# A change to a kernel

A Trainium2 kernel in raw Bass. Each change is traced through the code before it is run; then its result is given, and at the end why.

## The inputs

From the reference program:

~~~python
kernel_name = 'mk_lm_tower_d1_tok_ids512_r4_37d9fa'
~~~

The reference program's inputs, by name, type and shape:

~~~text
x: int32 [8, 1024]
L0_tok_emb_2: float32 [25000, 128]
L0_tok_emb_3: float32 [25000, 128]
L0_tok_emb_4: float32 [25000, 128]
L0_tok_proj_w: float32 [128, 384]
L0_tok_proj_b: float32 [128]
L0_attn_dw: float32 [128, 128, 3]
L0_attn_db: float32 [128]
L0_attn_wq_cr: float32 [128, 128]
L0_attn_bq_cr: float32 [128]
L0_attn_wk_cr: float32 [128, 128]
L0_attn_bk_cr: float32 [128]
L0_attn_wv_cr: float32 [128, 128]
L0_attn_bv_cr: float32 [128]
L0_attn_ln_cr_g: float32 [128]
L0_attn_ln_cr_b: float32 [128]
L0_attn_wq_d: float32 [128, 128]
L0_attn_bq_d: float32 [128]
L0_attn_wk_d: float32 [128, 128]
L0_attn_bk_d: float32 [128]
L0_attn_wv_d: float32 [128, 128]
L0_attn_bv_d: float32 [128]
L0_attn_ln_d_g: float32 [128]
L0_attn_ln_d_b: float32 [128]
L0_attn_wq_c: float32 [128, 128]
L0_attn_bq_c: float32 [128]
L0_attn_wk_c: float32 [128, 128]
L0_attn_bk_c: float32 [128]
L0_attn_wv_c: float32 [128, 128]
L0_attn_bv_c: float32 [128]
L0_attn_ln_c_g: float32 [128]
L0_attn_ln_c_b: float32 [128]
L0_attn_temp: float32 []
L0_attn_gw: float32 [3, 384]
L0_attn_gb: float32 [3]
L0_ffn_W_router: float32 [128, 32]
L0_ffn_b_router: float32 [32]
L0_ffn_W_up: float32 [8, 128, 341]
L0_ffn_b_up: float32 [8, 341]
L0_ffn_W_down: float32 [32, 341, 128]
L0_ffn_b_down: float32 [32, 128]
~~~

## The kernel

This version passes the check below. Parts that the changes do not touch are left out, as marked.

~~~python
from contextlib import ExitStack
import concourse.bass as bass
from concourse import mybir
ALU = mybir.AluOpType
ACT = mybir.ActivationFunctionType
AX_X = mybir.AxisListType.X
F32 = mybir.dt.float32
F32R = mybir.dt.float32r
BF16 = mybir.dt.bfloat16
I32 = mybir.dt.int32
F16 = mybir.dt.float16
B, S, C = 8, 1024, 128
P = 128
NT = S // P
TOK = B * S
TT = TOK // P
VOCAB = 25000
SD = S // 2
XODD = SD + 2
NE, GROUP = 32, 4
NG = NE // GROUP
DFF = 341
FC = 3
FP = (DFF + 1) // FC
TOPK = TOK // NE
HALVES = TOPK // P
LN_EPS = 1e-5
NORM_EPS = 1e-8
SCALE = 1.0 / float(C) ** 0.5
VW = 132
XW = C + NE
BR = 3
UNITS = NT * BR
CHUNKS = P // NE
SPLIT = 1152
EARLY = 5
STEP = 7
BITS = 30
WCOL, _at = {}, 0
for _name, _width in (("conv", 3 * C), ("q_cr", C), ("k_cr", C), ("q_d", C), ("k_d", C), ("qk_c", 2 * C),
                      ("v_cr", VW), ("v_d", VW), ("v_c", VW)):
    WCOL[_name] = (_at, _at + _width)
    _at += _width
WSPLIT = _at
for _name, _width in (("v_nat", 3 * C), ("proj", 3 * C), ("router", NE)):
    WCOL[_name] = (_at, _at + _width)
    _at += _width
WALL = _at
COL = dict(db=0, bq_cr=1, bk_cr=2, bq_d=3, bk_d=4, ln_g=5, ln_b=8, bv=11, gw=14)
NCOL = 23
ROW, _at = {}, 0
for _name, _width in (("proj_b", C), ("bqk_c", 2 * C), ("bv", 3 * C), ("ln_g", 3 * C), ("ln_b", 3 * C),
                      ("b_router", NE), ("gb", 3), ("temp", 1)):
    ROW[_name] = (_at, _at + _width)
    _at += _width
NROW = _at
CON, _at = {}, 0
for _name, _width in (("ident", P), ("same", P), ("upto", P), ("after", P), ("below", P), ("slot", TOPK),
                      ("slotcol", HALVES), ("slotmid", HALVES)):
    CON[_name] = (_at, _at + _width)
    _at += _width
NCON = _at
NEAR = 2 * P
WHO = dict(gram="av", xT="av", qk_raw="v", down="av", q_d="av", k_d="av", q_cr="av", k_cr="av", q_c="av", k_c="av",
           v_cr="v", v_dc="v", x2T="a", route="v", probT="a")
AHEAD_OF_LOOP = """gram0 gram1 gram2 gram3 gram4 gram5 gram6 xT0 k_d0 gram7 q_d0 qk_raw0 gram8 qk_raw1 q_cr0 v_dc0 v_dc1 v_dc2 v_dc3
    xT1 down0 k_d1 k_cr0 qk_raw2 qk_raw3 v_cr0 v_cr1"""
# ... lines 68 to 90 stand in the diff
PLACED = {}
for _b in range(B + 1):
    for _i, _line in enumerate(DRAIN if _b == B else LAST if _b == B - 1 else FIRST if _b == 0 else SECOND if _b == 1 else STEADY):
        for _where, _part in enumerate(_line.split("|")):
            _kept = [n for n in (named(word, _b) for word in _part.split()) if 0 <= n[1] < B]
            PLACED[_b * UNITS + _i, _where] = range(len(ITEMS), len(ITEMS) + len(_kept))
            ITEMS += _kept
AT = {item: k for k, item in enumerate(ITEMS)}
SLOT_OF = {ITEMS[k]: s for (s, _), ks in PLACED.items() for k in ks}
A_COUNT, V_COUNT = [0], [0]
for _name, _s, _j in ITEMS:
    A_COUNT.append(A_COUNT[-1] + ("a" in WHO[_name] and (_name, _j) != ("gram", NT)))
    V_COUNT.append(V_COUNT[-1] + ("v" in WHO[_name] and (_name, _j) != ("gram", 0)))
def a_done(*item):
    return A_COUNT[AT[item] + 1]
def v_done(*item):
    return V_COUNT[AT[item] + 1]
def routed(s, j):
    return range(*((0, 4), (4, 7 if s == B - 1 else 8), (7, 8))[j])
def items_at(s):
    return (*PLACED.get((s, 0), ()), *PLACED.get((s, 1), ()))
PARTS = NT * (2 * BR - 1)
def part(i, half=None):
    t, br = i // BR, i % BR
    return t * (2 * BR - 1) + max(2 * br - 1, 0) + ((1 if br else 0) if half is None else half) + 1
UNIT_LONG = 4.9
USED_AT = dict(first=1.5, half0=2.2, half1=2.6, second=4.8)
HELD = dict(item=2.7, half=1.7)
BEFORE, TURNED_ON, _last, _free = {}, {}, {BANK[k]: k for k in range(PRE)}, [0.0, 0.0, 0.0]
for k in range(4, PRE):
    BEFORE[k] = k - 4
for _s in range(N + TAIL):
    _turns = [(_s - 1, half) for half in range(2 if (_s - 1) % BR else 1)] if 0 <= _s - 1 < N else []
    _users = [(k, "first") for k in PLACED.get((_s, 0), ())] + [(_turn, f"half{_turn[1]}") for _turn in _turns]
    for _user, _where in _users + [(k, "second") for k in PLACED.get((_s, 1), ())]:
        _ring = min(range(3), key=lambda j: _free[j])
        _start = max(_s * UNIT_LONG + USED_AT[_where], _free[_ring])
        _free[_ring] = _start + HELD["item" if isinstance(_user, int) else "half"]
        BEFORE[_user] = _last[_ring]
        _last[_ring] = _user
        if isinstance(_user, int):
            BANK.append(_ring)
        else:
            TURNED_ON[_user] = _ring
def build_program(nc, x_tok, emb, weights, cols, rows, consts, cand_bits, w_up, b_up, w_down, out):
    table = nc.dram_tensor("token_table", (TOK, XW), F32, kind="Internal").ap()
    with ExitStack() as ctx:
        def sb(name, shape, dt=F32):
            return ctx.enter_context(nc.sbuf_tensor(name, shape, dt))
        def sem(name):
            return ctx.enter_context(nc.semaphore(name))
        attn = ExitStack()
        def asb(name, shape, dt=F32):
            return attn.enter_context(nc.sbuf_tensor(name, shape, dt))
        scores = ctx.enter_context(nc.psum_tensor("scores", [P, 4 * 512], F32))
        turned = ctx.enter_context(nc.psum_tensor("turned", [P, 2 * 512], F32))
        mixed = ctx.enter_context(nc.psum_tensor("mixed", [P, 2 * 512], F32))
        con = sb("con", [P, NEAR])
# ... lines 149 to 218 left out
        gate_r = asb("gate_r", [P, 2, 3])
# ... lines 220 to 269 left out
        gate_r_ok = sem("gate_r_ok")
        scale_ok = sem("scale_ok")
        u_ok = sem("u_ok")
        z_g = sem("z_g")
        h1_ok = sem("h1_ok")
# ... lines 275 to 292 left out
        def R(name):
            return row[:, ROW[name][0]:ROW[name][1]]
# ... lines 295 to 314 left out
        def _(sp):
# ... lines 316 to 326 left out
            for b in range(B):
                for half in range(2):
                    t = b * NT + half * 4
                    sp.wait_ge(h1_ok, t + 4)
# ... lines 331 to 334 left out
        def _(pe):
# ... lines 336 to 476 left out
            def score(n):
                b, i = divmod(n, UNITS)
                t, br = i // BR, i % BR
                if n >= 2:
                    pe.wait_ge(exped, n - 1)
                if t == 0:
                    pe.wait_ge(item_v, max(v_done(("q_cr", "q_d", "q_c")[br], b, 0),
                                           *(v_done(("k_cr", "k_d", "k_c")[br], b, half) for half in range(1 if br == 0 else 2))))
                if t == NT // 2:
                    pe.wait_ge(item_v, v_done(("q_cr", "q_d", "q_c")[br], b, 1))
                lhs = q_hi[br][:, t * P:(t + 1) * P], q_lo[br][:, t * P:(t + 1) * P]
                for half in range(1 if br == 0 else 2):
                    at = (n % 2) * S + half * 512
                    last = product(scores[:, at:at + 512], lhs, (k_hi[b % 2][br][:, half * 512:(half + 1) * 512],
                                                                 k_lo[b % 2][br][:, half * 512:(half + 1) * 512]))
# ... lines 492 to 500 left out
            def mix(n, half):
                b, i = divmod(n, UNITS)
                t, br = i // BR, i % BR
                pe.wait_ge(pT_ok, b * PARTS + part(i, half))
                if half == 0:
# ... lines 506 to 510 left out
                    if t == 0:
                        pe.wait_ge(item_v, max(v_done("v_cr", b, 1), v_done("v_cr", b, 0)) if br == 0 else
                                   max(v_done("v_dc", b, j) for j in range(NT)))
                last_half = half == (0 if br == 0 else 1)
                for j in range(half * 4, half * 4 + 4):
                    vals = v0[b % 2][:, j, :] if br == 0 else v12[b % 2][:, j, br - 1, :]
# ... lines 517 to 524 left out
            for s in range(N + TAIL):
                if s < N:
# ... lines 527 to 529 left out
                if 0 <= s - 1 < N:
                    turn(s - 1, 0)
                if 0 <= s - 1 < N and (s - 1) % BR:
                    turn(s - 1, 1)
                if 0 <= s - 2 < N:
                    mix(s - 2, 0)
                if 0 <= s - 2 < N and (s - 2) % BR:
# ... lines 537 to 540 left out
        def _(dve):
            def setup():
# ... lines 543 to 547 left out
                for i in range(BR):
                    step(dve.tensor_scalar(gate_w[:, 3 * i:3 * i + 3], col[:, COL["gw"] + 3 * i:COL["gw"] + 3 * i + 3],
                                           col[:, COL["ln_g"] + i:COL["ln_g"] + i + 1], None, ALU.mult))
# ... lines 551 to 560 left out
                step(dve.tensor_scalar(inv_temp[:], R("temp"), 0.01, None, ALU.max))
                for name in ("q_cr", "q_d"):
                    dve.tensor_scalar(W(name), W(name), SCALE, None, ALU.mult)
                    last = dve.tensor_scalar(col[:, COL["b" + name]:COL["b" + name] + 1],
                                             col[:, COL["b" + name]:COL["b" + name] + 1], SCALE, None, ALU.mult)
# ... lines 566 to 570 left out
                for i, name in enumerate(("v_cr", "v_d", "v_c")):
                    dve.tensor_reduce(v_mean[:, i:i + 1], W(name, 0, C), AX_X, ALU.add, negate=True)
                    last = dve.tensor_reduce(v_mean[:, BR + i:BR + i + 1], R("bv")[:, i * C:(i + 1) * C], AX_X, ALU.add,
# ... lines 574 to 576 left out
                step(dve.tensor_scalar(v_mean[:], v_mean[:], 1.0 / C, None, ALU.mult))
                dve.wait_ge(setup_v, 11)
                for i, name in enumerate(("v_cr", "v_d", "v_c")):
                    dve.tensor_scalar(W(name, 0, C), W(name, 0, C), v_mean[:, i:i + 1], None, ALU.add)
                    dve.tensor_scalar(bias_row[:, i * VW:i * VW + C], R("bv")[:, i * C:(i + 1) * C],
# ... lines 582 to 587 left out
                for m in range(2):
                    last = dve.tensor_tensor(logit9[:, m, :, BR:BR + 1], bank(3)[:, 0:3].unsqueeze(2), R("gb").unsqueeze(2), ALU.add)
# ... lines 590 to 594 left out
            def hashes():
# ... lines 596 to 602 left out
                def modulo(v, quot, quot_i):
                    step(dve.tensor_scalar(quot, v, 1.0 / VOCAB, None, ALU.mult))
                    step(dve.tensor_copy(quot_i, quot))
                    step(dve.tensor_copy(quot, quot_i))
                    step(dve.scalar_tensor_tensor(out=v, in0=quot, scalar=-float(VOCAB), in1=v,
                                                  op0=ALU.mult, op1=ALU.add))
                    step(dve.tensor_scalar(quot, v, 0.0, float(VOCAB), ALU.is_lt, ALU.mult))
                    step(dve.tensor_tensor(v, v, quot, ALU.add))
                    step(dve.tensor_scalar(quot, v, float(VOCAB), -float(VOCAB), ALU.is_ge, ALU.mult))
                    step(dve.tensor_tensor(v, v, quot, ALU.add))
                def longer(g, n):
                    step(dve.scalar_tensor_tensor(out=hashed[:, g, 0:n], in0=(hashed[:, g - 1, 0:n] if g else xw[:, 0:n]),
                                                  scalar=64.0, in1=xw[:, g + 1:g + 1 + n], op0=ALU.mult, op1=ALU.add))
# ... lines 616 to 638 left out
            def token(k, s, t):
# ... lines 640 to 642 left out
                if s >= 2:
                    dve.wait_ge(h1_ok, (s - 2) * NT + t + 1)
                at = h[:, (s % 2) * NT + t, :]
                dve.tensor_tensor(at, item_bank(k)[:, 3 * P:4 * P], R("proj_b"), ALU.add).then_inc(item_v, 1)
# ... lines 647 to 652 left out
            def cos_scale(s):
# ... lines 654 to 656 left out
                dve.tensor_scalar(inv_norm[:, 0:2 * NT:2], inv_norm[:, 0:2 * NT:2], inv_temp[:, 0:1], None,
                                  ALU.mult).then_inc(norm_v, 1)
                dve.wait_ge(norm_v, s * 2 + 2)
                for half in range(2):
                    part_qk = qk_raw[:, half * 4:half * 4 + 4, :].rearrange("p t (w c) -> p (t w) c", c=C)
                    dve.tensor_tensor(part_qk, part_qk, inv_norm[:, half * 8:half * 8 + 8].unsqueeze(2).to_broadcast([P, 8, C]),
                                      ALU.mult).then_inc(qk_ready, 1)
            def route_logits(k, s, j):
# ... lines 665 to 668 left out
                dve.tensor_tensor(r_log[:, 0:m, :], item_bank(k)[:, 0:m * NE].rearrange("p (t e) -> p t e", e=NE),
                                  R("b_router").unsqueeze(1).to_broadcast([P, m, NE]), ALU.add).then_inc(item_v, 1)
# ... lines 671 to 675 left out
            def route_probs(s, j):
# ... lines 677 to 683 left out
                dve.tensor_tensor(prob[:, s * NT + t0:s * NT + t0 + m, :], r_exp[:, 0:m, :], inverse, ALU.mult).then_inc(route_v, 1)
                dve.tensor_tensor(trow[:, t0:t0 + m, C:XW], r_exp[:, 0:m, :], inverse, ALU.mult).then_inc(prob_ok, 1)
            def evict(k):
# ... lines 687 to 691 left out
                    low(k, xT_half(xT_lo, j), by_parity(item_bank(k)), xT_half(xT_hi, j))
                elif name == "down":
                    low_bias(k, down_lo[:], item_bank(k), col[:, COL["db"]:COL["db"] + 1], down_hi[:])
                elif name in ("q_cr", "q_d"):
                    br = ("q_cr", "q_d").index(name)
                    low_bias(k, by_parity(q_lo[br][:, at]), from_parity(item_bank(k)), col[:, COL["b" + name]:COL["b" + name] + 1],
                             by_parity(q_hi[br][:, at]))
                elif name in ("k_cr", "k_d"):
                    br = ("k_cr", "k_d").index(name)
                    low_bias(k, k_lo[s % 2][br][:, at], item_bank(k), col[:, COL["b" + name]:COL["b" + name] + 1], k_hi[s % 2][br][:, at])
                elif name == "q_c":
                    low(k, by_parity(q_lo[2][:, at]), from_parity(item_bank(k)), by_parity(q_hi[2][:, at]))
                elif name == "k_c":
                    low(k, k_lo[s % 2][2][:, at], item_bank(k), k_hi[s % 2][2][:, at])
                elif name == "v_cr":
                    add_bias(k, v0[s % 2][:, 2 * j:2 * j + 2, :], item_bank(k)[:, 0:2 * VW].rearrange("p (t c) -> p t c", c=VW),
                             bias_row[:, 0:VW].unsqueeze(1).to_broadcast([P, 2, VW]))
                elif name == "v_dc":
                    add_bias(k, v12[s % 2][:, j, :, :].rearrange("p i c -> p (i c)"), item_bank(k)[:, 0:2 * VW], bias_row[:, VW:3 * VW])
                elif name == "qk_raw":
                    add_bias(k, qk_raw[:, 2 * j:2 * j + 2, :], item_bank(k).rearrange("p (t c) -> p t c", c=2 * C),
                             R("bqk_c").unsqueeze(1).to_broadcast([P, 2, 2 * C]))
                elif name == "route":
                    route_logits(k, s, j)
            def maxima(n):
                width = SD if n % BR == 0 else S
                dve.wait_ge(scored, n + 1)
                dve.tensor_reduce(neg_max[:, n % 4:n % 4 + 1], scores[:, (n % 2) * S:(n % 2) * S + width], AX_X,
                                  ALU.max, negate=True).then_inc(maxed, 1)
            def output(n):
                t, br = n // BR, n % BR
                dve.wait_ge(pv_done, n + 1)
                dve.tensor_copy(o[:, t % 4, br, :], mixed[:, 0:VW]).then_inc(o_ok, 1)
            def tile_stats(n):
                m = n % 2
                dve.wait_ge(o_ok, BR * n + BR)
                for br in range(BR):
                    last = dve.bn_stats(st[:, m, br, :], o[:, n % 4, br, 0:C])
                last.then_inc(o_stats, 1)
                dve.wait_ge(o_stats, n + 1)
                dve.nop(nofuse=True)
                for br in range(BR):
                    last = dve.bn_aggr(mv[:, m, br, :], st[:, m, br, :])
                last.then_inc(o_mv, 1)
            def tile_gate_logits(n):
                m = n % 2
                dve.wait_ge(rstd_ok, n + 1)
                dve.tensor_tensor(logit9[:, m, :, 0:BR], o[:, n % 4, :, C:C + 3].rearrange("p i g -> p g i"),
                                  rstd[:, m, :].unsqueeze(1).to_broadcast([P, 3, BR]), ALU.mult).then_inc(logit_c, 1)
                dve.wait_ge(logit_c, n * 2 + 1)
                dve.tensor_reduce(logit[:, m, :], logit9[:, m, :, :], AX_X, ALU.add).then_inc(logit_c, 1)
                dve.wait_ge(logit_c, n * 2 + 2)
                dve.tensor_reduce(logit_nm[:, m:m + 1], logit[:, m, :], AX_X, ALU.max, negate=True).then_inc(logit_ok, 1)
            def tile_gate(n):
                m = n % 2
                dve.wait_ge(gate_ok, n + 1)
                dve.reciprocal(gate_inv[:, m:m + 1], gate_sum[:, m:m + 1]).then_inc(gate_c, 1)
                dve.wait_ge(gate_c, n + 1)
# ... lines 750 to 763 stand in the diff
                dve.bn_stats(st2[:, m, :], h1[:, n % NT, :]).then_inc(st2_ok, 1)
                dve.wait_ge(st2_ok, n + 1)
                dve.nop(nofuse=True)
                dve.bn_aggr(mv2[:, m, :], st2[:, m, :]).then_inc(mv2_ok, 1)
            hashes()
            setup()
            for k in range(PRE):
                evict(k)
# ... lines 772 to 791 stand in the diff
                            route_probs(*ITEMS[k][1:])
                for k in items_at(s + 1):
                    name, seq, j = ITEMS[k]
                    if name == "k_c" and j == 0:
                        cos_scale(seq)
        @block.scalar
        def _(act):
            def high(k, dst, src, bias=0.0):
                act.wait_ge(item_full, k + 1)
                act.activation(dst, src, ACT.Identity, bias=bias).then_inc(item_a, 1)
            def gram_copy(k, t):
                act.wait_ge(item_full, k + 1)
                src, dst = item_bank(k)[:, 0:3 * P].rearrange("p (g t) -> p g t", t=P), gramT_of(t)
                for g0, g1, at in (((0, 2, slice(1, P)), (2, 3, slice(2, P))) if t == 0 else
                                   ((0, 1, slice(0, P)), (1, 3, slice(0, P - 1))) if t == NT - 1 else
                                   ((0, 3, slice(0, P)),)):
                    last = act.activation(dst[:, g0:g1, at], src[:, g0:g1, at], ACT.Identity)
                last.then_inc(item_a, 1)
            def norm_squares(s, i):
                act.wait_ge(item_v, v_done("qk_raw", s, i))
                for t in (2 * i, 2 * i + 1):
                    for which in range(2):
                        last = act.activation(square[:, t, which * C:(which + 1) * C], qk_raw[:, t, which * C:(which + 1) * C],
                                              ACT.Square, accum_out=norm[:, 2 * t + which:2 * t + which + 1])
                    last.then_inc(sq_ready, 1)
            def evict(k):
                name, s, j = ITEMS[k]
                at = slice(j * 512, j * 512 + 512)
                if name == "gram" and j < NT:
                    gram_copy(k, j)
                elif name == "xT":
                    high(k, xT_half(xT_hi, j), by_parity(item_bank(k)))
                elif name == "down":
                    high(k, down_hi[:], item_bank(k), col[:, COL["db"]:COL["db"] + 1])
                elif name in ("q_cr", "q_d"):
                    high(k, by_parity(q_hi[("q_cr", "q_d").index(name)][:, at]), from_parity(item_bank(k)), col[:, COL["b" + name]:COL["b" + name] + 1])
                elif name in ("k_cr", "k_d"):
                    high(k, k_hi[s % 2][("k_cr", "k_d").index(name)][:, at], item_bank(k), col[:, COL["b" + name]:COL["b" + name] + 1])
                elif name == "q_c":
                    high(k, by_parity(q_hi[2][:, at]), from_parity(item_bank(k)))
                elif name == "k_c":
                    high(k, k_hi[s % 2][2][:, at], item_bank(k))
                elif name == "x2T":
                    tiles = routed(s, j)
                    act.wait_ge(item_full, k + 1)
                    act.activation(x2T[:, tiles[0] % 4 * P:(tiles[-1] % 4 + 1) * P], item_bank(k)[:, 0:len(tiles) * P],
                                   ACT.Identity).then_inc(item_a, 1)
                elif name == "probT":
                    m = min(512, (TT // CHUNKS - 1) * P - j * 512)
                    act.wait_ge(item_full, k + 1)
                    act.wait_ge(pv_done, (B - 1) * UNITS)
                    act.activation(probT[:, j * 512:j * 512 + m], item_bank(k)[:, 0:m], ACT.Identity).then_inc(item_a, 1)
            def route_exp(s, j):
                m = len(routed(s, j))
                act.wait_ge(route_v, (s * 2 + j) * 5 + 2)
                act.activation(r_exp[:, 0:m, :], r_sub[:, 0:m, :], ACT.Exp).then_inc(route_e, 1)
            def tile_gate_exp(n):
                m = n % 2
                act.wait_ge(logit_ok, n + 1)
                act.activation(gate_e[:, m, :], logit[:, m, :], ACT.Exp, bias=logit_nm[:, m:m + 1],
                               accum_out=gate_sum[:, m:m + 1]).then_inc(gate_ok, 1)
            def exponent(n):
                t, br = n // BR, n % BR
                b, i = divmod(n, UNITS)
                width = SD if br == 0 else S
                act.wait_ge(maxed, n + 1)
                if n >= 2:
                    act.wait_ge(turn_done, (n - 2) // UNITS * PARTS + part((n - 2) % UNITS))
                act.activation(probs[:, n % 2, 0:width], scores[:, (n % 2) * S:(n % 2) * S + width], ACT.Exp,
                               bias=neg_max[:, n % 4:n % 4 + 1],
                               accum_out=exp_sum[:, t % 4, br:br + 1]).then_inc(exped, 1)
            def keep_turned(n, half):
                b, i = divmod(n, UNITS)
                if n >= 2 and half == 0:
                    act.wait_ge(pv_done, n - 1)
                act.wait_ge(turn_done, b * PARTS + part(i, half))
                act.activation(pT[:, n % 2, half * 512:half * 512 + 512], shared_bank(TURNED_ON[n, half]), ACT.Identity).then_inc(pT_ok, 1)
            def normalise(s, half):
                act.wait_ge(ln1_rstd, s * 2 + half + 1)
                for t in range(half * 4, half * 4 + 4):
                    act.activation(xn[:, t, :], h[:, (s % 2) * NT + t, :], ACT.Identity, bias=shift1[:, t:t + 1],
                                   scale=rstd1[:, t:t + 1]).then_inc(x_ready, 1)
            def tile_x2(n):
                m, t, b = n % 2, n % NT, n // NT
                if t % 4 == 0 and b > 0:
                    act.wait_ge(row_stored[t // 4], b * 16)
                act.wait_ge(rstd2_ok, n + 1)
                act.activation(trow[:, t, 0:C], h1[:, t, :], ACT.Identity, bias=shift2[:, m:m + 1],
                               scale=rstd2[:, m:m + 1]).then_inc(x2_ok, 1)
            act.wait_ge(loaded, 64)
            act.wait_ge(weights_ready, 1)
            for k in range(PRE):
                evict(k)
                if ITEMS[k] == ("gram", 0, 6):
                    normalise(0, 0)
                if ITEMS[k] == ("q_cr", 0, 0):
                    normalise(0, 1)
                if ITEMS[k][0] == "qk_raw":
                    norm_squares(0, ITEMS[k][2])
            for s in range(N + TAIL):
                for k in PLACED.get((s - 1, 1), ()):
                    evict(k)
                if s % BR == 1 and 0 <= s - 7 < N:
                    tile_gate_exp((s - 7) // BR)
                for where in range(2):
# ... lines 897 to 904 stand in the diff
                    keep_turned(s - 1, 0)
                if s < N:
                    exponent(s)
                if 0 <= s - 1 < N and (s - 1) % BR:
                    keep_turned(s - 1, 1)
                for k in (*PLACED.get((s - 1, 1), ()), *PLACED.get((s, 0), ())):
                    if ITEMS[k][0] == "qk_raw":
                        norm_squares(*ITEMS[k][1:])
                for k in items_at(s + 2):
                    if ITEMS[k][0] == "xT":
                        normalise(*ITEMS[k][1:])
        @block.gpsimd
        def _(pool):
            def gathers(s, t):
                if t >= 4:
                    pool.wait_ge(item_full, AT["gram", s, t - 4] + 1)
                elif s > 0:
                    pool.wait_ge(item_full, AT["gram", s - 1, t + 4] + 1)
                for g in range(3):
                    pool.indirect_dma_start(gram[:, t % 4, g, :], None, emb[g],
                                            bass.IndirectOffsetOnAxis(ap=ids[:, s, t, g:g + 1], axis=0)
                                            ).then_inc(gathered[t % 4], 16)
            def token_rstd(s, half):
                part = rstd1[:, half * 4:half * 4 + 4]
                pool.wait_ge(ln1_mv, s * NT + half * 4 + 4)
                pool.nop(nofuse=True)
                move = shift1[:, half * 4:half * 4 + 4]
                pool.tensor_scalar(move, mv1[:, half * 4:half * 4 + 4, 0], -1.0, None, ALU.mult)
                pool.tensor_scalar(part, mv1[:, half * 4:half * 4 + 4, 1], LN_EPS, None, ALU.add).then_inc(ln1_g, 1)
                pool.wait_ge(ln1_g, s * 4 + half * 2 + 1)
                pool.tensor_tensor(part, part, m_half[:, 0:4], ALU.pow).then_inc(ln1_g, 1)
                pool.wait_ge(ln1_g, s * 4 + half * 2 + 2)
                pool.tensor_tensor(move, move, part, ALU.mult).then_inc(ln1_rstd, 1)
            def cos_norm(s):
                pool.wait_ge(sq_ready, s * NT + NT)
                pool.tensor_tensor(norm[:], norm[:], p_half[:], ALU.pow).then_inc(norm_g, 1)
                pool.wait_ge(norm_g, s * 2 + 1)
                pool.nop(nofuse=True)
                pool.tensor_scalar(norm[:], norm[:], NORM_EPS, None, ALU.add).then_inc(norm_g, 1)
            def tile_rstd(n):
                m = n % 2
                pool.wait_ge(exped, BR * n + BR)
                s = exp_sum[:, n % 4, :]
                pool.tensor_tensor(sum_sq[:, m, :], s, s, ALU.mult).then_inc(rstd_g, 1)
                pool.wait_ge(rstd_g, n * 3 + 1)
                pool.nop(nofuse=True)
                pool.tensor_scalar(var_eps[:, m, :], sum_sq[:, m, :], LN_EPS, None, ALU.mult).then_inc(rstd_g, 1)
                pool.wait_ge(rstd_g, n * 3 + 2)
                pool.wait_ge(o_mv, n + 1)
                pool.tensor_tensor(var_eps[:, m, :], var_eps[:, m, :], mv[:, m, :, 1], ALU.add).then_inc(rstd_g, 1)
                pool.wait_ge(rstd_g, n * 3 + 3)
                pool.tensor_tensor(rstd[:, m, :], var_eps[:, m, :], m_half[:, 0:BR], ALU.pow).then_inc(rstd_ok, 1)
            def tile_sum(n):
                m, t, b = n % 2, n % NT, n // NT
                pool.wait_ge(scale_ok, n + 1)
                pool.tensor_tensor(zb[:, m, :, :], R("ln_b").rearrange("p (i c) -> p i c", c=C),
                                   gate[:, m, :].unsqueeze(2).to_broadcast([P, BR, C]), ALU.mult).then_inc(z_g, 1)
# ... lines 962 to 968 stand in the diff
                pool.wait_ge(z_g, n * 4 + 4)
                if t % 4 == 0 and b > 0:
                    pool.wait_ge(h1_stored[t // 4], b * 16)
                pool.tensor_tensor(h1[:, t, :], u[:, m, 0, :], u[:, m, 2, :], ALU.add).then_inc(h1_ok, 1)
            def tile_rstd2(n):
                m = n % 2
                pool.wait_ge(mv2_ok, n + 1)
                if n >= 2:
                    pool.wait_ge(x2_ok, n - 1)
                pool.tensor_scalar(shift2[:, m:m + 1], mv2[:, m, 0:1], -1.0, None, ALU.mult)
                pool.tensor_scalar(ve2[:, m:m + 1], mv2[:, m, 1:2], LN_EPS, None, ALU.add).then_inc(ve2_ok, 1)
                pool.wait_ge(ve2_ok, n + 1)
                pool.tensor_tensor(rstd2[:, m:m + 1], ve2[:, m:m + 1], m_half[:, 0:1], ALU.pow).then_inc(pow2_ok, 1)
                pool.wait_ge(pow2_ok, n + 1)
                pool.tensor_tensor(shift2[:, m:m + 1], shift2[:, m:m + 1], rstd2[:, m:m + 1], ALU.mult).then_inc(rstd2_ok, 1)
            pool.memset(xwi[:], 0).then_inc(setup_g, 1)
            pool.memset(wide[:], 0.0).then_inc(setup_g, 1)
            pool.memset(mean_w[:], 1.0 / C).then_inc(setup_g, 1)
            pool.memset(m_half[:], -0.5).then_inc(setup_g, 1)
            pool.memset(p_half[:], 0.5).then_inc(setup_g, 1)
            pool.memset(xT_hi[:, SD:XODD].bitcast(F32), 0.0)
            pool.memset(xT_lo[:, SD:XODD].bitcast(F32), 0.0).then_inc(setup_g, 1)
            pool.memset(gramT[:, 0, :, 0:1], 0.0)
            pool.memset(gramT[:, 0, 2, 1:2], 0.0)
            pool.memset(gramT[:, 3, 1:3, P - 1:P], 0.0).then_inc(setup_g, 1)
            pool.wait_ge(setup_g, 7)
            pool.wait_ge(ids_ready, 2)
            for t in range(NT):
                gathers(0, t)
                if t == 6:
                    token_rstd(0, 0)
            token_rstd(0, 1)
            cos_norm(0)
            for s in (2, 3):
                for k in items_at(s):
# ... lines 1004 to 1015 stand in the diff
                        token_rstd(seq, j)
                    if name == "k_c" and j == 0:
                        cos_norm(seq)
                for k in items_at(s + 4):
                    name, seq, j = ITEMS[k]
                    if name == "gram" and j < NT:
                        gathers(seq, j)
        first_part.__exit__(None, None, None)
        attn.close()
        experts(nc, ctx, consts, con, prob, probT, (bits_i, bits_x, bits_in), (*h1_stored, *row_stored), scores, turned, mixed, table,
                w_up, b_up, w_down, out)
def experts(nc, ctx, consts, con, prob, probT, bits, stored, scores, turned, mixed, table, w_up, b_up, w_down, out):
    CT = TT // CHUNKS
    RW = P + 2
    GE = 8
    GROUPS = NE // GE
    OUT_OF_REACH = 2.0 * TOK
    def sb(name, shape, dt=F32):
        return ctx.enter_context(nc.sbuf_tensor(name, shape, dt))
    def sem(name):
        return ctx.enter_context(nc.semaphore(name))
    far = sb("far", [P, NCON - NEAR])
    far_in = sem("far_in")
    def K(name):
        lo, hi = CON[name]
        return con[:, lo:hi] if hi <= NEAR else far[:, lo - NEAR:hi - NEAR]
    ident = K("ident")
    less_one = sb("less_one", [P, P], F16)
    less_two = sb("less_two", [P, P], F16)
    fours = sb("fours", [NE + 1, P], F16)
    limits = sb("limits", [NE + 1, 2], F16)
    bits_i, bits_x, bits_in = bits
    odd = sb("odd", [P, CT * P - SPLIT])
    below = sb("below", [P, CT * P], BF16)
    below_a = sb("below_a", [P, CT * P - SPLIT], BF16)
    count = sb("count", [P, 1], F16)
    count_a = sb("count_a", [P, 1], F16)
    cand = sb("cand", [P, 1], I32)
    if_kept = sb("if_kept", [P, 1], I32)
    if_dropped = sb("if_dropped", [P, 1], I32)
    thr = sb("thr", [P, NE])
    ones_bf = sb("ones_bf", [P, P], BF16)
    upto_bf = sb("upto_bf", [P, P], BF16)
    after_bf = sb("after_bf", [P, P], BF16)
    below_bf = sb("below_bf", [P, P], BF16)
    slot_bf = sb("slot_bf", [P, TOPK], BF16)
    over = sb("over", [P, TT, NE], BF16)
    tie = sb("tie", [P, TT, NE], BF16)
    reach_bf = sb("reach_bf", [P, TT, NE], BF16)
    far_down = sb("far_down", [P, P], BF16)
    earlier = sb("earlier", [TT, TT, GE], BF16)
    tile_sums = sb("tile_sums", [TT, GROUPS, 2, GE], BF16)
    ties_before = sb("ties_before", [TT, GROUPS, TT, GE], BF16)
    chosen = sb("chosen", [P, TT + 1, NE], BF16)
    ranks = sb("ranks", [TT, NE, RW], BF16)
    before = sb("before", [TT, NE])
    reached = sb("reached", [TT, NE, TOPK], BF16)
    less = sb("less", [P, NE * HALVES, P], BF16)
# ... lines 1074 to 1300 left out
    def _(dve):
# ... lines 1302 to 1346 left out
        def count_before(g):
            dve.wait_ge(made, 6)
            dve.wait_ge(sums_a, g + 1)
            dve.tensor_tensor(ties_before[:, g, :, :], earlier[:],
                              tile_sums[:, g, 1, :].unsqueeze(1).to_broadcast([TT, TT, GE]), ALU.mult).then_inc(ties_ok, 1)
        def choose(g):
# ... lines 1353 to 1357 left out
            dve.scalar_tensor_tensor(out=chosen[:, 1:TT + 1, at], in0=place_bank(g).rearrange("p (t e) -> p t e", e=GE),
                                     scalar=float(TOPK), in1=reach_bf[:, :, at], op0=ALU.is_le, op1=ALU.mult
# ... lines 1360 to 1375 left out
        def find_rows(g):
# ... lines 1377 to 1388 left out
            dve.tensor_scalar(second, second, 0.5, P / 2.0, ALU.mult, ALU.add)
            at = slice(e0 * HALVES, e1 * HALVES)
            dve.tensor_scalar(slot_f[:, at], tile_no[:, at], float(P), -float(P), ALU.mult, ALU.add).then_inc(slots_v, 1)
# ... lines 1392 to 1406 left out
        def weigh(e):
# ... lines 1408 to 1410 left out
            for half in range(HALVES):
                last = dve.tensor_scalar(yw[:, e % EB, half, :],
                                         down_bank[:, half * C:(half + 1) * C],
                                         xg[:, e % XB, half, C + e:C + e + 1], None, ALU.mult)
# ... lines 1415 to 1535 left out
def kernel(**inputs):
# ... lines 1537 to 1545 left out
    for br in ("cr", "d", "c"):
        parts += [a(f"wv_{br}").T, zero3]
    parts += [a(f"wv_{br}") for br in ("cr", "d", "c")]
# ... lines 1549 to 1582 left out
~~~

## The check

Each version is built for the chip and then run in the instruction-level simulator with its race detector on. The run must end, and the outputs must be finite and agree with the reference within bounds. A version can fail by a data race, a semaphore race, a deadlock, NaN or inf, wrong values, a read of memory that it has not written, or a refusal by the build. The simulator fills memory that was never written with NaN and refuses most reads of bytes that still belong to an earlier tile. The race detector takes semaphore waits and drains, with what follows from them, as order. Queue order serves between TensorE's matmuls and transposes, except in the row-tile case below; on another engine it does not order a compute instruction's write after an earlier compute instruction's read, whatever the distance. It also counts as data races, when nothing orders them, two engines on one PSUM bank and 32-partition quadrant, reads included; two matmuls from different row tiles of one tiling mode into one bank and quadrant; and two Pool instructions in which different Q7 cores both read or both write the same 16 partitions, the cores being counted from each operand's start partition. A wait on an engine's compute instruction covers its earlier compute instructions. Most reads of SBUF or PSUM bytes last written under another tensor's name are refused, padding included.

## Change 1, to the kernel above

~~~diff
--- before.py
+++ after.py
@@ -68,23 +68,23 @@
 FIRST = ("v_dc4 v_dc5 | v_dc6 v_dc7", "k_c0 k_c1 | q_c0", "gram0+ | q_d1", "| gram1+", "q_cr1 | gram2+", "q_c1 | gram3+",
          "| gram4+", "gram5+ |", "gram6+ |", "| gram7+", "xT0+ | gram8+", "k_d0+ | qk_raw0+", "qk_raw1+ | v_dc0+",
          "| gram0++", "xT1+ |", "k_d1+ | qk_raw2+", "down0+ | qk_raw3+", "k_cr0+ | gram1++", "q_d0+ | v_cr0+",
-         "v_cr1+ | v_dc1+", "k_c0+ | gram2++", "k_c1+ | v_dc2+ v_dc3+", "x2T0 q_c0+ | v_dc4+ gram3++",
-         "q_cr0+ route0 | v_dc5+ gram4++")
+         "v_cr1+ | v_dc1+", "k_c0+ | gram2++", "k_c1+ | v_dc2+ v_dc3+", "q_c0+ | v_dc4+ gram3++",
+         "x2T0 q_cr0+ | v_dc5+ gram4++ route0")
 SECOND = ("v_dc6 | v_dc7", "q_d1 | gram5+", "q_cr1 | q_c1", "xT0+ |", "gram6+ | v_dc0+", "k_d0+ | v_dc1+",
-          "gram7+ | v_dc2+", "qk_raw0+ | v_dc3+", "| gram8+", "x2T1- | qk_raw1+", "| route1-", "| gram0++", "xT1+ |",
+          "gram7+ | v_dc2+", "qk_raw0+ | v_dc3+", "| gram8+", "| qk_raw1+", "x2T1- |", "| gram0++ route1-", "xT1+ |",
           "k_d1+ | qk_raw2+", "down0+ | qk_raw3+", "k_cr0+ | gram1++", "q_d0+ | v_cr0+", "q_cr0+ | gram2++",
-          "k_c0+ | v_cr1+", "k_c1+ | v_dc4+", "q_c0+ | gram3++", "gram4++ | v_dc5+", "x2T0 | v_dc6+", "gram5++ v_dc7+ | route0")
+          "k_c0+ | v_cr1+", "k_c1+ | v_dc4+", "q_c0+ | gram3++", "gram4++ | v_dc5+", "gram5++ | v_dc6+", "x2T0 v_dc7+ | route0")
 STEADY = ("q_d1 | xT0+", "q_c1 | q_cr1", "k_d0+ | v_dc0+", "gram6+ | v_dc1+", "qk_raw0+ | v_dc2+", "gram7+ | v_dc3+",
-          "qk_raw1+ |", "gram8+ |", "|", "x2T1- |", "xT1+ | route1-", "k_d1+ | qk_raw2+", "down0+ | qk_raw3+",
+          "qk_raw1+ |", "gram8+ |", "|", "|", "xT1+ | x2T1-", "k_d1+ route1- | qk_raw2+", "down0+ | qk_raw3+",
           "k_cr0+ | q_d0+", "q_cr0+ | v_cr0+", "v_cr1+ | gram0++", "k_c0+ | gram1++", "k_c1+ | v_dc4+", "q_c0+ | gram2++",
-          "gram3++ | v_dc5+", "gram4++ | v_dc6+", "x2T0 | v_dc7+", "gram5++ | route0", "|")
+          "gram3++ | v_dc5+", "gram4++ | v_dc6+", "gram5++ | v_dc7+", "x2T0 |", "route0 |")
 LAST = tuple(line + extra for line, extra in zip(STEADY, ("",) * 4 + (" probT0", "", " probT1", "", " probT2") + ("",) * 15))
-DRAIN = ("|", "|", "|", "probT3- |", "|", "x2T1- |", "route1- |", "|", "x2T2- |", "route2- |")
+DRAIN = ("|", "|", "|", "probT3- |", "|", "|", "x2T1- |", "route1- |", "|", "x2T2- |", "route2- |")
 def named(word, b):
     bare = word.rstrip("+-")
     return bare[:-1], b + word.count("+") - word.count("-"), int(bare[-1])
 N = B * UNITS
-TAIL = 14
+TAIL = 15
 ITEMS = [named(word, 0) for word in AHEAD_OF_LOOP.split()]
 PRE = len(ITEMS)
 BANK = [k % 4 for k in range(PRE)]
@@ -750,14 +750,15 @@
                 dve.scalar_tensor_tensor(out=gate_r[:, m, :], in0=gate_e[:, m, :], scalar=gate_inv[:, m:m + 1],
                                          in1=rstd[:, m, :], op0=ALU.mult, op1=ALU.mult).then_inc(gate_r_ok, 1)
                 dve.tensor_scalar(gate[:, m, :], gate_e[:, m, :], gate_inv[:, m:m + 1], None, ALU.mult).then_inc(scale_ok, 1)
-                dve.wait_ge(gate_r_ok, n + 1)
-                if n >= 2:
-                    dve.wait_ge(h1_ok, n - 1)
-                for br in range(BR):
-                    last = dve.scalar_tensor_tensor(out=u[:, m, br, :], in0=o[:, n % 4, br, 0:C],
-                                                    scalar=gate_r[:, m, br:br + 1], in1=R("ln_g")[:, br * C:(br + 1) * C],
-                                                    op0=ALU.mult, op1=ALU.mult)
-                last.then_inc(u_ok, 1)
+            def tile_gain(n, br):
+                m = n % 2
+                if br == 0:
+                    dve.wait_ge(gate_r_ok, n + 1)
+                    if n >= 2:
+                        dve.wait_ge(h1_ok, n - 1)
+                dve.scalar_tensor_tensor(out=u[:, m, br, :], in0=o[:, n % 4, br, 0:C],
+                                         scalar=gate_r[:, m, br:br + 1], in1=R("ln_g")[:, br * C:(br + 1) * C],
+                                         op0=ALU.mult, op1=ALU.mult).then_inc(u_ok, 1)
             def tile_h1_stats(n):
                 m = n % 2
                 dve.wait_ge(h1_ok, n + 1)
@@ -772,20 +773,22 @@
             for s in range(N + TAIL):
                 if 0 <= s - 3 < N:
                     output(s - 3)
-                if s % BR == 2 and 0 <= s - 5 < N:
-                    tile_stats((s - 5) // BR)
                 for k in PLACED.get((s - 1, 1), ()):
                     evict(k)
                 if s < N:
                     maxima(s)
+                if s % BR == 2 and 0 <= s - 5 < N:
+                    tile_stats((s - 5) // BR)
                 for k in PLACED.get((s, 0), ()):
                     evict(k)
-                if s % BR == 0 and 0 <= s - 9 < N:
-                    tile_h1_stats((s - 9) // BR)
+                if s % BR == 1 and 0 <= s - 10 < N:
+                    tile_h1_stats((s - 10) // BR)
                 if s % BR == 0 and 0 <= s - 6 < N:
                     tile_gate_logits((s - 6) // BR)
                 if s % BR == 1 and 0 <= s - 7 < N:
                     tile_gate((s - 7) // BR)
+                if 0 <= (s - 7) // BR < N // BR:
+                    tile_gain((s - 7) // BR, (s - 7) % BR)
                 for where in range(2):
                     for k in PLACED.get((s - 1 - where, where), ()):
                         if ITEMS[k][0] == "route":
@@ -897,8 +900,8 @@
                     for k in PLACED.get((s - 1 - where, where), ()):
                         if ITEMS[k][0] == "route":
                             route_exp(*ITEMS[k][1:])
-                if s % BR == 2 and 0 <= s - 11 < N:
-                    tile_x2((s - 11) // BR)
+                if s % BR == 0 and 0 <= s - 12 < N:
+                    tile_x2((s - 12) // BR)
                 for k in PLACED.get((s, 0), ()):
                     evict(k)
                 if 0 <= s - 1 < N:
@@ -962,7 +965,7 @@
                 pool.wait_ge(z_g, n * 4 + 1)
                 pool.tensor_tensor(zb[:, m, 0, :], zb[:, m, 0, :], h[:, (b % 2) * NT + t, :], ALU.add).then_inc(z_g, 1)
                 pool.wait_ge(z_g, n * 4 + 2)
-                pool.wait_ge(u_ok, n + 1)
+                pool.wait_ge(u_ok, n * BR + BR)
                 pool.tensor_tensor(u[:, m, :, :], u[:, m, :, :], zb[:, m, :, :], ALU.add).then_inc(z_g, 1)
                 pool.wait_ge(z_g, n * 4 + 3)
                 pool.tensor_tensor(u[:, m, 0, :], u[:, m, 0, :], u[:, m, 1, :], ALU.add).then_inc(z_g, 1)
@@ -1004,12 +1007,12 @@
                     if ITEMS[k][0] == "gram":
                         gathers(*ITEMS[k][1:])
             for s in range(N + TAIL):
-                if s % BR == 2 and 0 <= s - 8 < N:
-                    tile_sum((s - 8) // BR)
+                if s % BR == 0 and 0 <= s - 9 < N:
+                    tile_sum((s - 9) // BR)
                 if s % BR == 2 and 0 <= s - 5 < N:
                     tile_rstd((s - 5) // BR)
-                if s % BR == 1 and 0 <= s - 10 < N:
-                    tile_rstd2((s - 10) // BR)
+                if s % BR == 2 and 0 <= s - 11 < N:
+                    tile_rstd2((s - 11) // BR)
                 for k in items_at(s + 2):
                     name, seq, j = ITEMS[k]
                     if name == "xT":
~~~

### Trace

**Step 1. The hunks in order.**
- Tables: FIRST, SECOND, STEADY and DRAIN move x2T, route and some gram, v_dc items. This touches ITEMS, PLACED, BANK, BEFORE, A_COUNT and V_COUNT. In STEADY, `gram5++` moves from line 22 to line 21. TAIL goes from 14 to 15.
- Vector: the `u` products leave `tile_gate` and become `tile_gain(n, br)`, with one `u_ok` increment each.
- Vector loop: `tile_stats` follows `maxima`; `tile_h1_stats` moves from s = 3n+9 to 3n+10; `tile_gain` runs at 3n+7, 3n+8 and 3n+9, after both evict loops.
- Scalar loop: `tile_x2` moves from 3n+11 to 3n+12.
- Pool: `tile_sum` waits `u_ok, n * BR + BR`. `tile_sum` moves from 3n+8 to 3n+9 and `tile_rstd2` from 3n+10 to 3n+11.

**Step 2. Trip counts.** N = 8·24 = 192, so there are 64 tiles. For s < 7, `(s - 7) // BR` is negative and `0 <=` excludes it. At s = 7 it gives (0, 0), at s = 9 (0, 2), and at s = 198 (63, 2). The loop runs to s = 206. The last `tile_x2` is at 3·63+12 = 201. DRAIN starts at 192, so `x2T2-` on line 9 is at 201 and `route2-` at 202. Nothing falls off the end.

**Step 3. The count of `u_ok`.** Each tile gives three increments, all by Vector. Pool waits 3n+3: 3 for tile 0, 63 for tile 20 and 192 for tile 63. Can a later tile's increment meet an earlier wait? Value 3n+3 is reached only by the third product of tile n, so the count agrees.

**Step 4. Reuse of `u`, `gate_r`, `gate`.**
- `u[:, m]` for n+2 is written after `dve.wait_ge(h1_ok, n - 1)`, which for n+2 reads n+1, the end of Pool's `tile_sum(n)`. The wait stands at br 0, ahead of br 1 and 2.
- `gate_r[:, m, :]` is last read at s = 3n+9 and rewritten at 3n+13. That rewrite waits `gate_ok` n+3, which follows `logit_ok` n+3 from Vector at s = 3n+12, after the read. The chain through Scalar orders the write.
- `gate[:, m, :]` is read by Pool in `tile_sum(n)`. Vector has waited `h1_ok` n+1 in `tile_h1_stats(n)` at s = 3n+10, before 3n+13.

No race stands here.

**Step 5. Reuse of `o`.** The read of `o[:, n % 4, 2, ...]` now happens at 3n+9. The slot is rewritten from `output(3n+12)` at s = 3n+15, behind `pv_done` 3n+13. That follows `pT_ok`, the transposes, `exped` and `maxed` for unit 3n+12, whose increment Vector issues at s = 3n+12, later than the gain. The order holds across engines, which matters because the Trainium skill's VectorE page says the drain between Vector ops is no data fence.

**Step 6. `mv2`, `st2`, `h1`.** `tile_h1_stats(n+2)` waits `h1_ok` n+3. Pool issues that at its s = 3n+15, after `tile_rstd2(n)` at 3n+11, so the old `mv2` has been read. `st2` is covered because Pool's `u_ok` wait for n+2 covers the earlier `bn_aggr(n)`. These close.

**Step 7. Who else waits on `h1_ok`?** The producer moved later: the final product of tile n went from s = 3n+7 to s = 3n+9 on Vector. `token` says:

`if s >= 2: dve.wait_ge(h1_ok, (s - 2) * NT + t + 1)`

This stands on Vector, in front of the `h` write that `tile_sum` must have read before. Vector therefore waits for a Pool result that needs Vector's own `tile_gain(n, 2)`. The question is whether every such token comes after that gain in Vector's program.

The call of `token` in `evict` is left out. The mapping follows from the printed counts: V_COUNT leaves out `("gram", 0)` and A_COUNT leaves out `("gram", NT)`. Vector thus handles gram 1 to 8 and Scalar gram 0 to 7. With t in 0 to 7, gram j carries token t = j-1.

**Step 8. The gram++ items by table.** A first-position item is evicted at local step i, a second-position item at i+1. Token t needs the gain finished at local 3t+9.
- FIRST (b = 0): gram1++ on line 17, second, is evicted at 18 and needs 9. gram4++ on line 23, second, is evicted at 24 and needs 18. gram5 of sequence 2 is SECOND's `gram5+` on line 1, second, evicted at global 26; it needs 21. All are in order.
- SECOND (b = 1): gram4++ on line 21, first, needs 18. gram5++ on line 22, first, needs 21; the gain at 21 precedes it. In order.
- STEADY (b = 2 to 5, where b+2 < 8): gram1++ on line 16, second, is evicted at 17 and needs 9. gram2++ on line 18, second, is evicted at 19 and needs 12. gram3++ on line 19, first, needs 15. gram4++ on line 20, first, needs 18. gram5++ on line 21, first, needs 21: the same iteration.

**Step 9. The order inside that iteration.** Take b = 2, line 21: s = 48+21 = 69. The item is (gram, 4, 5), so the call is `token(k, 4, 4)` with `h1_ok >= (4-2)*8 + 4 + 1 = 21`. `h1_ok` reaches 21 only from `tile_sum(20)`. That waits `u_ok >= 20*3 + 3 = 63`, and the 63rd increment is `tile_gain(20, 2)`. `(s - 7) // BR = 62 // 3 = 20` and `62 % 3 = 2`, so it is issued at s = 69.

In the Vector body, `for k in PLACED.get((s, 0), ()): evict(k)` stands above `tile_gain((s - 7) // BR, (s - 7) % BR)`. Vector blocks in the evict at `h1_ok >= 21`; the gain lies behind that wait in the same stream. Pool blocks at `u_ok >= 63` with 62 posted. Neither can move.

**Step 10. Can anything else release it?** The only printed `h1_ok` increment is the last `tensor_tensor` of `tile_sum`, one per tile. `u_ok` is incremented only in `tile_gain`. The Trainium skill's PSUM page calls the VectorE queue strict FIFO, so the gain cannot pass the wait. In the old text the product of tile 20 was issued at s = 67 and `gram5++` sat on line 22 (s = 70), three steps later; both moves together use up that margin.

**Step 11. The remaining places.** `x2T0` on STEADY line 22 needs `tile_x2` of t = 3, at local 21; `x2T1-` on line 10 needs t = 7 at local 33, which is line 9 of the next sequence. Both have room. The item moves alter bank rings through the same BEFORE computation. No earlier build refusal shows; the operands of `tile_gain` are those of the old products.

**Step 12. Weighing.** The cycle between Vector and Pool at s = 69 is certain on every schedule, since it rests on one queue's own order. No race was found in the earlier steps. The only inferred link is t = j-1 for a gram item, which the two counts pin down. The forecast is that the run stops in a deadlock in sequence 2, with Vector at `h1_ok` and Pool at `u_ok`.

Verdict before the run: it deadlocks (chance of passing: 4 in 100).

### Result

The version deadlocked.

~~~text
DeadlockException: Deadlock detected!
simulate(): machine quiescent with 11 timeline(s) still parked — deadlock:
  Core 0: DVE waits for PL, PL waits for DVE.
  The program has branches, so an instruction said to be still to come may never run.
  Core 0: DVE is stuck at I-8815 (TensorTensor, kernel.py:646): h1_ok (Sem146) is 20 and must be >= 21. PL I-14822 (TensorTensor, kernel.py:975) would add 1, but comes 3 instructions after I-14817, where PL is stuck; 43 more instructions would add to it.
  Core 0: PL is stuck at I-14817 (TensorTensor, kernel.py:969): u_ok (Sem144) is 62 and must be >= 63. DVE I-8828 (TensorScalarPtr, kernel.py:759) would add 1, but comes 8 instructions after I-8815, where DVE is stuck; 129 more instructions would add to it.
  Core 0: PE is stuck at I-2927 (EventSemaphore, just before kernel.py:432): item_v (Sem116) is 148 and must be >= 149. DVE I-8815 (TensorTensor, kernel.py:646) would add 1, but DVE is stuck at it; 156 more instructions would add to it.
  Core 0: SP is stuck at I-81 (DMACopy
~~~

## Trying a fix

Steps 8 to 10 found this: `gram5++` on STEADY line 21 holds Vector at h1_ok 20 of 21, while Pool stays at u_ok 62 of 63. The repair can evict the token after `tile_gain(20, 2)`; the second position supplies that without undoing the split gains.

~~~diff
--- before.py
+++ after.py
@@ -78,5 +78,5 @@
           "qk_raw1+ |", "gram8+ |", "|", "|", "xT1+ | x2T1-", "k_d1+ route1- | qk_raw2+", "down0+ | qk_raw3+",
           "k_cr0+ | q_d0+", "q_cr0+ | v_cr0+", "v_cr1+ | gram0++", "k_c0+ | gram1++", "k_c1+ | v_dc4+", "q_c0+ | gram2++",
-          "gram3++ | v_dc5+", "gram4++ | v_dc6+", "gram5++ | v_dc7+", "x2T0 |", "route0 |")
+         "gram3++ | v_dc5+", "gram4++ | v_dc6+", "| v_dc7+ gram5++", "x2T0 |", "route0 |")
 LAST = tuple(line + extra for line, extra in zip(STEADY, ("",) * 4 + (" probT0", "", " probT1", "", " probT2") + ("",) * 15))
 DRAIN = ("|", "|", "|", "probT3- |", "|", "|", "x2T1- |", "route1- |", "|", "x2T2- |", "route2- |")
~~~

In the second position the item is evicted at s = 70, after `tile_gain(20, 2)` at s = 69, so Pool can raise `h1_ok` to 21 first. The same holds for b = 3 to 5, and the other gram places keep their margins. The new risk is the recomputed rings with two second items on one line; FIRST already has such lines, and all counts follow `ITEMS`. A race hidden behind the deadlock remains possible but is unlikely. Chance of passing: 87 in 100.

The patched version passed the check.

The pass confirms that evicting `gram5++` a step later ends the deadlock, and that the split gains and the recomputed rings run clean in the simulator; it was not run on a chip. This cures the order with no added wait. It gives up the item's first place on line 21, and its eviction returns to s = 70, the step it had before the change. Moving it to line 22 is another place, untested.

## Why change 1 failed

The deciding rule is strict FIFO on VectorE, from the Trainium skill's PSUM page, together with the code's waits: an instruction behind a blocked wait on its own queue cannot release that wait. Before the change a distance of three loop steps on that queue kept the gains ahead of the token, and no wait enforced it. A chip would hang too (not run).

The trace in hindsight. The forecast was right, and by the true cause. Steps 8 to 10 decided it, and they hold on recount: the table line, the gain at local 3t+9 and the two waits that block each other. One detail of step 1 is false, without effect on the forecast: no v_dc item changes its line or position in the tables, and of the gram items only `gram5++` does, in SECOND and in STEADY.

Step 7 inferred that gram j carries token j-1, because the call of `token` is left out. The printed wait for 21 settles it for this item. The message also bears out one increment per tile for `h1_ok` (43 after the next) and three per tile for `u_ok` (129 after the next). The failing run stopped before it could test steps 4 to 6 in full; the patched version, which keeps those lines, ran to the end with no race.

To carry over. When work is moved later on an in-order engine queue, or a wait is moved earlier, compare the loop step of the work, and its place within the loop body, with every wait on that same queue that another engine can meet only after that work. Do this for each schedule table: here SECOND kept one step of margin, while STEADY had none left.
